# Ordering of the Vector and GpSimd halves of the low-part weight subtraction in the steady loop

A Trainium2 kernel in raw Bass, reviewed for correctness before it was run.

## The reference

~~~python
import numpy as np
import jax
import jax.numpy as jnp
def _softmax(x, axis=-1):
    return jax.nn.softmax(x, axis=axis)
def _gelu(x):
    return jax.nn.gelu(x, approximate=True)
def _silu(x):
    return jax.nn.silu(x)
def _sigmoid(x):
    return jax.nn.sigmoid(x)
def _layernorm(x, axis=-1, eps=1e-05):
    m = jnp.mean(x, axis=axis, keepdims=True)
    v = jnp.var(x, axis=axis, keepdims=True)
    return (x - m) / jnp.sqrt(v + eps)
def _scatter_add(tgt, idx, src, axis=0):
    return tgt.at[idx].add(src)
def _segment_sum(src, seg, n):
    return jax.ops.segment_sum(src, seg, n)
kernel_name = 'mk_adaln_ffn_d1_seqx_r2_3c370b'
def setup_inputs(seed: int=0):
    np.random.seed(seed)
    _w = jnp.asarray
    def _rec_inputs():
        import jax
        import jax.numpy as jnp
        _rk = jax.random.key(seed)
        x = -0.0003929 + 0.9999 * jax.random.normal(jax.random.fold_in(_rk, 1), (128, 128, 512), jnp.float32)
        _lenS = 128 - jax.random.randint(jax.random.fold_in(_rk, 7), (128,), 0, max(1, 128 // 4) + 1, jnp.int32)
        _lenS2 = 128 - jax.random.randint(jax.random.fold_in(_rk, 8), (128,), 0, max(1, 128 // 4) + 1, jnp.int32)
        itok_B_0_63 = jax.random.randint(jax.random.fold_in(_rk, 11), (128,), 0, 64, jnp.int32)
        return (x, itok_B_0_63)
    x, itok_B_0_63 = _rec_inputs()
    def _L0_cond_setup():
        import jax, jax.numpy as jnp
        import numpy as np
        NUM_CATEGORIES = 64
        INPUT_DIM = 512
        HIDDEN_DIM = 512
        B = 128
        S = 64
        key = jax.random.key(seed)
        kx, kc, kw = jax.random.split(key, 3)
        x = jax.random.normal(kx, (B, S, INPUT_DIM), dtype=jnp.float32)
        cat_ids = jax.random.randint(kc, (B,), 0, NUM_CATEGORIES, dtype=jnp.int32)
        W = 0.02 * jax.random.normal(kw, (NUM_CATEGORIES, INPUT_DIM, HIDDEN_DIM), dtype=jnp.float32)
        b = jnp.zeros((NUM_CATEGORIES, HIDDEN_DIM), dtype=jnp.float32)
        return {'x': x, 'cat_ids': cat_ids, 'W': W, 'b': b}
    _L0_cond_all = _L0_cond_setup()
    _L0_cond_in = {k: v for k, v in _L0_cond_all.items() if k in ('W', 'b')}
    del _L0_cond_all
    def _L0_ffn_setup():
        import jax, jax.numpy as jnp
        import numpy as np
        EPS = 1e-08
        key = jax.random.key(seed)
        kx, kw = jax.random.split(key)
        x = jax.random.normal(kx, (8, 2048, 512), dtype=jnp.float32)
        weight = jax.random.normal(kw, (512, 512), dtype=jnp.float32) * (1.0 / np.sqrt(512))
        return {'x': x, 'weight': weight}
    _L0_ffn_all = _L0_ffn_setup()
    _L0_ffn_in = {k: v for k, v in _L0_ffn_all.items() if k in ('weight',)}
    del _L0_ffn_all
    return {'x': x, 'itok_B_0_63': itok_B_0_63, 'L0_cond_W': _L0_cond_in['W'], 'L0_cond_b': _L0_cond_in['b'], 'L0_ffn_weight': _L0_ffn_in['weight']}
def reference(x, itok_B_0_63, L0_cond_W, L0_cond_b, L0_ffn_weight):
    import jax
    import jax.numpy as jnp
    def _L0_cond_ref(x, cat_ids, W, b):
        import jax, jax.numpy as jnp
        import numpy as np
        NUM_CATEGORIES = 64
        INPUT_DIM = 512
        HIDDEN_DIM = 512
        B = 128
        S = 64
        selected_W = W[cat_ids]
        selected_b = b[cat_ids]
        out = jnp.einsum('bsd,bdh->bsh', x, selected_W) + selected_b[:, None, :]
        return out
    def _L0_ffn_ref(x, weight):
        import jax, jax.numpy as jnp
        import numpy as np
        EPS = 1e-08
        w_scale = jnp.mean(jnp.abs(weight)) + EPS
        u = weight / w_scale
        w_quant = u + jax.lax.stop_gradient(jnp.clip(jnp.round(u), -1.0, 1.0) - u)
        a_scale = jnp.max(jnp.abs(x), axis=-1, keepdims=True) + EPS
        z = jnp.clip(x / a_scale * 127.0, -128.0, 127.0)
        a_quant = z + jax.lax.stop_gradient(jnp.round(z) - z)
        y = jnp.einsum('bsi,oi->bso', a_quant, w_quant)
        y = y * (w_scale * a_scale / 127.0)
        return y
    x = x + _L0_ffn_ref(_L0_cond_ref(x, itok_B_0_63, L0_cond_W, L0_cond_b), L0_ffn_weight)
    return x
_drawn_inputs = setup_inputs
def setup_inputs(seed=0):
    import zlib
    import numpy as np
    out = dict(_drawn_inputs(seed))
    spreads = {'L0_cond_b': (0.0, 0.1)}
    factors = {}
    for name, (base, spread) in spreads.items():
        noise = np.random.default_rng([zlib.crc32(name.encode()), seed]).standard_normal(out[name].shape)
        drawn = base * np.exp(spread * noise) if base else spread * noise
        out[name] = jnp.asarray(drawn.astype(out[name].dtype))
    for name, factor in factors.items():
        out[name] = (out[name] * factor).astype(out[name].dtype)
    return out
~~~

## The kernel before

This version passed the check below.

~~~python
import concourse.bass as bass
from concourse import mybir
from contextlib import ExitStack
F32 = mybir.dt.float32
F32R = mybir.dt.float32r
BF16 = mybir.dt.bfloat16
I32 = mybir.dt.int32
ALU = mybir.AluOpType
ACT = mybir.ActivationFunctionType
AX = mybir.AxisListType
P = 128
EPS = 1e-8
LEVELS = 127.0
ROUNDER = 1.5 * 2.0**23
NEW, W_OFFSET, BIAS_OFFSET, CATEGORY, COLUMNS = 0, 1, 2, 3, 4
def adaln_ffn(nc, x, itok, cond_w, cond_b, ffn_w, out):
    B, S, D = x.shape
    C, _, H = cond_w.shape
    O = ffn_w.shape[0]
    assert B == P and S == P and ffn_w.shape[1] == H and O == D
    KD, KH, KO = D // P, H // P, O // P
    U = 8
    W_RING, BIAS_RING, XT_RING, OUT_RING, Q_RING, PS_RING, STAT_RING = 4, 8, 4, 4, 2, 2, 4
    W_AHEAD, X_AHEAD, MM2_BEHIND = 3, 2, 2
    BUSY = (0, 11, 0)
    W_FREE = KD * H
    QUARTER = W_FREE // 4
    ACT_COLUMNS = W_FREE // 2
    POOL_COLUMNS = W_FREE // 2
    ctx = ExitStack()
    with ctx:
        def sb(name, shape, dt=F32):
            return ctx.enter_context(nc.sbuf_tensor("sb_" + name, shape, dt))
        def sem(name):
            return ctx.enter_context(nc.semaphore(name))
        w_raw = sb("w_raw", [P, W_RING * W_FREE])
        w_hi = sb("w_hi", [P, W_RING * W_FREE], F32R)
        w_lo = sb("w_lo", [P, W_RING * W_FREE], F32R)
        bias = sb("bias", [P, BIAS_RING * H])
        x_in = sb("x_in", [P, U, D])
        xT_hi = sb("xT_hi", [P, XT_RING, D], F32R)
        xT_lo = sb("xT_lo", [P, XT_RING, D], F32R)
        a_rounded = sb("a_rounded", [P, Q_RING, H])
        a_int = sb("a_int", [P, Q_RING, H], BF16)
        aT = sb("aT", [P, Q_RING, H], BF16)
        y_out = sb("y_out", [P, OUT_RING, O])
        absmax = sb("absmax", [P, STAT_RING])
        a_step = sb("a_step", [P, STAT_RING])
        a_inv = sb("a_inv", [P, STAT_RING])
        y_scale = sb("y_scale", [P, STAT_RING])
        ident = sb("ident", [P, P])
        ident_bf = sb("ident_bf", [P, P], BF16)
        ones = sb("ones", [P, P])
        rounder = sb("rounder", [P, 1])
        free_index = sb("free_index", [P, P])
        part_index = sb("part_index", [P, 1])
        cat_row_i = sb("cat_row_i", [P, B], I32)
        cat_col_i = sb("cat_col_i", [P, 1], I32)
        cat_row = sb("cat_row", [P, B])
        cat_col = sb("cat_col", [P, 1])
        key_row = sb("key_row", [P, B])
        key_col = sb("key_col", [P, 1])
        key_below = sb("key_below", [P, B])
        cat_below = sb("cat_below", [P, B])
        first_ids = sb("first_ids", [1, 3], I32)
        n_below = sb("n_below", [P, 1])
        rank = sb("rank", [P, 1])
        is_first = sb("is_first", [P, 1], BF16)
        later_cat = sb("later_cat", [P, B], BF16)
        place = sb("place", [P, B], BF16)
        cat_col_bf = sb("cat_col_bf", [P, 1], BF16)
        part_index_bf = sb("part_index_bf", [P, 1], BF16)
        n_cats_below = sb("n_cats_below", [P, 1], I32)
        slots = sb("slots", [P, 2], I32)
        w_offset_col = sb("w_offset_col", [P, 1], BF16)
        bias_offset_col = sb("bias_offset_col", [P, 1], BF16)
        table = sb("table", [1, B, COLUMNS], I32)
        element_table = sb("element_table", [1, B], I32)
        ffn_abs = sb("ffn_abs", [P, KO * H], BF16)
        ffn_raw = sb("ffn_raw", [P, KO, H])
        ffn_sum = sb("ffn_sum", [P, 1])
        w_scale = sb("w_scale", [P, 1])
        w_inv = sb("w_inv", [P, 1])
        ffn_plus = sb("ffn_plus", [P, KO, H], BF16)
        ffn_minus = sb("ffn_minus", [P, KO, H], BF16)
        ffn_tern = sb("ffn_tern", [P, KO, H], BF16)
        ffnT = sb("ffnT", [P, KH, O], BF16)
        marks = sb("marks", [P, 8])
        def ps(name, dt=F32):
            return ctx.enter_context(nc.psum_tensor("ps_" + name, [P, 512], dt))
        xT_ps = [ps(f"xT{n}") for n in range(PS_RING)]
        cond_ps = [ps(f"cond{n}") for n in range(PS_RING)]
        y_ps = [ps(f"y{n}") for n in range(PS_RING)]
        aT_ps = [ctx.enter_context(nc.psum_tensor(f"ps_aT{n}", [P, 1024], BF16)) for n in range(PS_RING)]
        cat_row_loaded = sem("cat_row_loaded")
        cat_col_loaded = sem("cat_col_loaded")
        ffn_loaded = sem("ffn_loaded")
        x_loaded = [sem(f"x_loaded{n}") for n in range(U)]
        w_loaded = [sem(f"w_loaded{n}") for n in range(U)]
        stored = [sem(f"stored{n}") for n in range(OUT_RING)]
        consts_done = sem("consts_done")
        start_dve = sem("start_dve")
        first_there = sem("first_there")
        placed = sem("placed")
        offsets_there = sem("offsets_there")
        ffn_summed = sem("ffn_summed")
        ffn_ternary = sem("ffn_ternary")
        table_done = sem("table_done")
        elements_done = sem("elements_done")
        counts_mm_done = sem("counts_mm_done")
        elements_mm_done = sem("elements_mm_done")
        table_mm_done = sem("table_mm_done")
        ffn_sum_mm_done = sem("ffn_sum_mm_done")
        ffn_T_done = sem("ffn_T_done")
        ffn_T_moved = sem("ffn_T_moved")
        ffn_T_moved_dve = sem("ffn_T_moved_dve")
        banks_opened = sem("banks_opened")
        start_hi_done = sem("start_hi_done")
        start_lo_done = sem("start_lo_done")
        pool_w_done = sem("pool_w_done")
        xT_done = sem("xT_done")
        x_hi_done = sem("x_hi_done")
        dve_hi_done = sem("dve_hi_done")
        x_lo_done = sem("x_lo_done")
        bias_seeded = sem("bias_seeded")
        cond_mm_done = sem("cond_mm_done")
        absmax_done = sem("absmax_done")
        a_step_done = sem("a_step_done")
        a_inv_done = sem("a_inv_done")
        y_scale_done = sem("y_scale_done")
        a_rounded_done = sem("a_rounded_done")
        a_taken = sem("a_taken")
        a_int_done = sem("a_int_done")
        aT_done = sem("aT_done")
        aT_moved = sem("aT_moved")
        y_mm_done = sem("y_mm_done")
        y_done = sem("y_done")
        cond_w_v = cond_w.rearrange("c (k p) h -> c p k h", p=P)
        block = ctx.enter_context(nc.Block())
        def row_of(eng, step, first, n):
            _, values = nc.values_load_multi_w_load_instructions(
                table[0:1, bass.ds(step, 1), first:first + n].rearrange("a s c -> a (s c)"),
                engines=[eng.engine], skip_runtime_bounds_check_because=
                "the table's entries are clamped or ranks among 128 when it is computed")
            return values
        def bounded(eng, value, most):
            return nc.s_assert_within(value, 0, most, skip_runtime_bounds_check_because=
                                      "the table's entries are clamped categories, ranks and slots")
        def element_of(eng, step):
            _, (element,) = nc.values_load_multi_w_load_instructions(
                element_table[0:1, bass.ds(step, 1)], engines=[eng.engine],
                skip_runtime_bounds_check_because="the elements of the table are ranks among 128")
            return bounded(eng, element, B - 1)
        def w_slot(eng, step):
            new, offset = row_of(eng, step, NEW, 2)
            return bounded(eng, new, 1), bounded(eng, offset, (W_RING - 1) * W_FREE)
        def over_steps(eng, body):
            for u in range(U):
                body(0, u, True, False)
            with eng.Fori(1, B // U - 1) as group:
                r0 = eng.snap(group * U)
                for u in range(U):
                    body(r0, u, False, False)
            for u in range(U):
                body(B - U, u, False, True)
        @block.sync
        def _(sp):
            sp.dma_start(cat_row_i[:, :], itok.rearrange("(a b) -> a b", a=1).to_broadcast([P, B])).then_inc(cat_row_loaded, 16)
            sp.dma_start(cat_col_i[:, :], itok.rearrange("(p a) -> p a", a=1)).then_inc(cat_col_loaded, 16)
            sp.dma_start(ffn_raw[:, :, :], ffn_w.rearrange("(k p) h -> p k h", p=P)).then_inc(ffn_loaded, 16)
            def store(step, u):
                element = element_of(sp, step)
                sp.dma_start(out[bass.ds(element, 1), :, :].rearrange("a s o -> (a s) o"),
                             y_out[:, u % OUT_RING, :]).then_inc(stored[u % OUT_RING], 16)
            def load_x(element, u):
                sp.dma_start(x_in[:, u, :],
                             x[bass.ds(element, 1), :, :].rearrange("a s d -> (a s) d")).then_inc(x_loaded[u], 16)
            def load_w(category, w_offset, bias_offset, u):
                sp.dma_start(
                    w_raw[:, bass.ds(w_offset, W_FREE)].rearrange("p (k h) -> p k h", k=KD),
                    cond_w_v[bass.ds(category, 1), :, :, :].rearrange("c p k h -> (c p) k h"),
                ).then_inc(w_loaded[u], 16)
                sp.dma_start(bias[:, bass.ds(bias_offset, H)],
                             cond_b[bass.ds(category, 1), :].to_broadcast([P, H])).then_inc(w_loaded[u], 16)
            sp.wait_ge(first_there, 1)
            _, (category, _, element) = nc.values_load_multi_w_load_instructions(
                first_ids[0:1, 0:3], engines=[sp.engine], skip_runtime_bounds_check_because=
                "a clamped category, and an element among 128")
            load_x(bounded(sp, element, B - 1), 0)
            load_w(bounded(sp, category, C - 1), 0, 0, 0)
            sp.wait_ge(elements_done, 1)
            for step in (1, 2):
                load_x(element_of(sp, step), step)
            sp.wait_ge(table_done, 1)
            def body(r0, u, first, last):
                r = r0 + u
                if not first:
                    sp.wait_ge(y_done, r - (U - 1))
                    store(r - U, u)
                if first and u == 0:
                    return
                new, w_offset, bias_offset, category = row_of(sp, r, NEW, 4)
                new = bounded(sp, new, 1)
                w_offset = bounded(sp, w_offset, (W_RING - 1) * W_FREE)
                bias_offset = bounded(sp, bias_offset, (BIAS_RING - 1) * H)
                category = bounded(sp, category, C - 1)
                with sp.If(new > 0):
                    if first and u >= W_RING:
                        if u - W_RING < W_AHEAD:
                            sp.wait_ge(start_lo_done, u - W_RING + KD - 1)
                            sp.wait_ge(pool_w_done, u - W_RING + 1)
                        else:
                            sp.wait_ge(absmax_done, u - W_RING - W_AHEAD + 2)
                    if not first or u - W_RING >= W_AHEAD:
                        sp.wait_ge(a_int_done, r - W_RING - W_AHEAD + 2)
                    load_w(category, w_offset, bias_offset, u)
                with sp.Else():
                    sp.sem_inc(w_loaded[u], 32)
                if not first or u >= 3:
                    load_x(element_of(sp, r), u)
            over_steps(sp, body)
            for u in range(U):
                sp.wait_ge(y_done, B - U + u + 1)
                store(B - U + u, u)
            for n in range(OUT_RING):
                sp.wait_ge(stored[n], 16 * (B // OUT_RING))
        @block.gpsimd
        def _(pool):
            pool.memset(ident[:, :], 1.0).then_inc(consts_done, 1)
            pool.memset(ones[:, :], 1.0).then_inc(consts_done, 1)
            pool.memset(rounder[:, :], ROUNDER).then_inc(consts_done, 1)
            pool.iota(free_index[:, :], [[1, P]], base=0, channel_multiplier=0,
                      allow_small_or_imprecise_dtypes=True).then_inc(consts_done, 1)
            pool.iota(part_index[:, :], [[1, 1]], base=0, channel_multiplier=1,
                      allow_small_or_imprecise_dtypes=True).then_inc(consts_done, 1)
            pool.wait_ge(consts_done, 5)
            pool.affine_select(out=ident[:, :], in_=ident[:, :], compare_op=ALU.is_equal, fill=0.0,
                               base=0, pattern=[[-1, P]], channel_multiplier=1).then_inc(consts_done, 1)
            def w_low(offset, n=POOL_COLUMNS):
                return pool.tensor_tensor(w_lo[:, bass.ds(offset, n)], w_raw[:, bass.ds(offset, n)],
                                          w_hi[:, bass.ds(offset, n)].bitcast(F32), ALU.subtract)
            pool.wait_ge(start_hi_done, KD)
            w_low((KD - 1) * H, H).then_inc(pool_w_done, 1)
            pool.wait_ge(table_done, 1)
            for step in (1, 2):
                new, offset = w_slot(pool, step)
                with pool.If(new > 0):
                    pool.wait_ge(start_hi_done, KD + step)
                    w_low(offset)
                pool.memset(marks[:, step:step + 1], 0.0).then_inc(pool_w_done, 1)
            def body(r0, u, first, last):
                r = r0 + u
                pool.wait_ge(a_rounded_done, r + 1)
                pool.sem_inc(a_taken, 1)
                pool.tensor_scalar(a_int[:, u % Q_RING, :], a_rounded[:, u % Q_RING, :],
                                   -ROUNDER, 1.0, ALU.add, ALU.mult).then_inc(a_int_done, 1)
                if not last or u + W_AHEAD < U:
                    new, offset = w_slot(pool, r + W_AHEAD)
                    with pool.If(new > 0):
                        pool.wait_ge(x_hi_done, r + X_AHEAD + 1)
                        w_low(offset)
            over_steps(pool, body)
        @block.scalar
        def _(act):
            def w_high(offset, n=W_FREE):
                return act.activation(w_hi[:, bass.ds(offset, n)], w_raw[:, bass.ds(offset, n)], ACT.Copy)
            def x_high(step, u):
                act.wait_ge(xT_done, step + 1)
                act.activation(xT_hi[:, u % XT_RING, :], xT_ps[u % PS_RING][:, :], ACT.Copy).then_inc(x_hi_done, 1)
            def bias_slot(step):
                (bias_offset,) = row_of(act, step, BIAS_OFFSET, 1)
                return bounded(act, bias_offset, (BIAS_RING - 1) * H)
            def seed(bias_offset, u):
                act.activation(cond_ps[u % PS_RING][:, :], bias[:, bass.ds(bias_offset, H)],
                               ACT.Copy).then_inc(bias_seeded, 1)
            act.wait_ge(consts_done, 3)
            act.activation(marks[:, 1:2], rounder[:, :], ACT.Abs)
            act.wait_ge(elements_mm_done, 1)
            act.activation(element_table[:, :], y_ps[1][0:1, 0:B], ACT.Copy).then_inc(elements_done, 1)
            act.wait_ge(ffn_loaded, 16)
            act.activation(ffn_abs[:, :], ffn_raw[:, :, :].rearrange("p k h -> p (k h)"), ACT.Abs,
                           accum_out=ffn_sum[:, 0:1]).then_inc(ffn_summed, 1)
            x_high(0, 0)
            act.wait_ge(w_loaded[0], 32)
            w_high(0, H).then_inc(start_hi_done, 1)
            act.wait_ge(banks_opened, PS_RING)
            seed(0, 0)
            for k in range(1, KD):
                w_high(k * H, H).then_inc(start_hi_done, 1)
            x_high(1, 1)
            act.wait_ge(table_done, 1)
            def start_high(step):
                new, offset = w_slot(act, step)
                with act.If(new > 0):
                    act.wait_ge(w_loaded[step], 32)
                    w_high(offset)
                act.activation(marks[:, 2 + step:3 + step], rounder[:, :], ACT.Copy).then_inc(start_hi_done, 1)
            start_high(1)
            bias_offset = bias_slot(1)
            act.wait_ge(w_loaded[1], 32)
            seed(bias_offset, 1)
            half = KH // PS_RING
            act.wait_ge(ffn_T_done, 1)
            act.activation(ffnT[:, 0:half, :].rearrange("p k o -> p (k o)"), aT_ps[0][:, 0:half * O],
                           ACT.Copy).then_inc(ffn_T_moved, 1)
            start_high(2)
            def body(r0, u, first, last):
                r = r0 + u
                if not last or u + PS_RING < U:
                    bias_offset = bias_slot(r + PS_RING)
                if not last or u + W_AHEAD < U:
                    new, offset = w_slot(act, r + W_AHEAD)
                    n = (u + W_AHEAD) % U
                    with act.If(new > 0):
                        act.wait_ge(w_loaded[n], (r + W_AHEAD - n) * (32 // U) + 32)
                        if not first or u:
                            act.wait_ge(cond_mm_done, r)
                        w_high(offset, ACT_COLUMNS)
                if not last or u + X_AHEAD < U:
                    if not first or u >= XT_RING - X_AHEAD:
                        act.wait_ge(cond_mm_done, r + X_AHEAD - XT_RING + 1)
                    x_high(r + X_AHEAD, (u + X_AHEAD) % U)
                def move(step, u):
                    act.wait_ge(aT_done, step + 1)
                    if not first or u >= Q_RING:
                        act.wait_ge(y_mm_done, step - Q_RING + 1)
                    act.activation(aT[:, u % Q_RING, :], aT_ps[u % PS_RING][:, 0:H], ACT.Copy).then_inc(aT_moved, 1)
                if not first or u:
                    move(r - 1, (u - 1) % U)
                if not first or u >= Q_RING:
                    act.wait_ge(a_int_done, r - Q_RING + 1)
                act.wait_ge(a_inv_done, r + 1)
                act.activation(a_rounded[:, u % Q_RING, :], cond_ps[u % PS_RING][:, :], ACT.Identity,
                               bias=rounder[:, 0:1], scale=a_inv[:, u % STAT_RING:u % STAT_RING + 1]).then_inc(a_rounded_done, 1)
                if last and u == U - 1:
                    move(r, u)
                if not last or u + PS_RING < U:
                    act.wait_ge(a_rounded_done, r + 1)
                    seed(bias_offset, (u + PS_RING) % U)
            over_steps(act, body)
        @block.vector
        def _(dve):
            begun = [0]
            def begin(instruction):
                begun[0] += 1
                instruction.then_inc(start_dve, 1)
            def done():
                dve.wait_ge(start_dve, begun[0])
            dve.wait_ge(cat_row_loaded, 16)
            begin(dve.tensor_scalar(cat_row[:, :], cat_row_i[:, :], 0.0, float(C - 1), ALU.max, ALU.min))
            dve.wait_ge(consts_done, 6)
            done()
            begin(dve.scalar_tensor_tensor(key_row[:, :], cat_row[:, :], float(B), free_index[:, :], ALU.mult, ALU.add))
            begin(dve.tensor_reduce(first_ids[0:1, 0:1], cat_row[0:1, :], AX.X, ALU.min))
            done()
            begin(dve.tensor_reduce(first_ids[0:1, 1:2], key_row[0:1, :], AX.X, ALU.min))
            done()
            dve.tensor_scalar(first_ids[0:1, 2:3], first_ids[0:1, 1:2], B - 1, None, ALU.bitwise_and).then_inc(first_there, 1)
            dve.wait_ge(cat_col_loaded, 16)
            begin(dve.tensor_scalar(cat_col[:, :], cat_col_i[:, :], 0.0, float(C - 1), ALU.max, ALU.min))
            done()
            begin(dve.scalar_tensor_tensor(key_col[:, :], cat_col[:, :], float(B), part_index[:, :], ALU.mult, ALU.add))
            begin(dve.tensor_scalar(cat_below[:, :], cat_row[:, :], cat_col[:, 0:1], None, ALU.is_lt))
            begin(dve.tensor_scalar(later_cat[:, :], cat_row[:, :], cat_col[:, 0:1], None, ALU.is_gt))
            done()
            begin(dve.tensor_copy(cat_col_bf[:, :], cat_col[:, :]))
            begin(dve.tensor_copy(part_index_bf[:, :], part_index[:, :]))
            begin(dve.tensor_scalar(key_below[:, :], key_row[:, :], key_col[:, 0:1], None, ALU.is_lt))
            begin(dve.tensor_reduce(n_below[:, :], cat_below[:, :], AX.X, ALU.add))
            done()
            begin(dve.tensor_reduce(rank[:, :], key_below[:, :], AX.X, ALU.add))
            done()
            begin(dve.tensor_tensor(is_first[:, :], rank[:, :], n_below[:, :], ALU.is_equal))
            dve.tensor_scalar(place[:, :], free_index[:, :], rank[:, 0:1], None, ALU.is_equal).then_inc(placed, 1)
            dve.wait_ge(counts_mm_done, 1)
            begin(dve.tensor_copy(n_cats_below[:, :], xT_ps[0][:, 0:1]))
            done()
            begin(dve.tensor_scalar(slots[:, 0:1], n_cats_below[:, :], W_RING - 1, None, ALU.bitwise_and))
            begin(dve.tensor_scalar(slots[:, 1:2], n_cats_below[:, :], BIAS_RING - 1, None, ALU.bitwise_and))
            done()
            begin(dve.tensor_scalar(w_offset_col[:, :], slots[:, 0:1], float(W_FREE), None, ALU.mult))
            dve.tensor_scalar(bias_offset_col[:, :], slots[:, 1:2], float(H), None, ALU.mult).then_inc(offsets_there, 1)
            begin(dve.tensor_copy(ident_bf[:, :], ident[:, :]))
            dve.wait_ge(table_mm_done, 1)
            dve.tensor_copy(table[:, :, :].rearrange("a b c -> a (b c)"), cond_ps[0][0:1, :]).then_inc(table_done, 1)
            dve.wait_ge(ffn_sum_mm_done, 1)
            begin(dve.tensor_scalar(w_scale[:, :], y_ps[0][:, 0:1], 1.0 / (O * H), EPS, ALU.mult, ALU.add))
            done()
            begin(dve.reciprocal(w_inv[:, :], w_scale[:, :]))
            done()
            begin(dve.tensor_scalar(ffn_plus[:, :, :], ffn_raw[:, :, :], w_inv[:, 0:1], 0.5, ALU.mult, ALU.is_gt))
            def w_low(offset, at=POOL_COLUMNS, n=W_FREE - POOL_COLUMNS):
                at = offset + at
                return dve.tensor_tensor(w_lo[:, bass.ds(at, n)], w_raw[:, bass.ds(at, n)],
                                         w_hi[:, bass.ds(at, n)].bitcast(F32), ALU.subtract)
            def x_low(step, u):
                dve.wait_ge(x_hi_done, step + 1)
                n = u % XT_RING
                dve.tensor_tensor(xT_lo[:, n, :], xT_ps[u % PS_RING][:, :], xT_hi[:, n, :].bitcast(F32),
                                  ALU.subtract).then_inc(x_lo_done, 1)
            x_low(0, 0)
            for k in range(KD - 1):
                dve.wait_ge(start_hi_done, k + 1)
                w_low(0, k * H, H).then_inc(start_lo_done, 1)
            begin(dve.tensor_scalar(ffn_minus[:, :, :], ffn_raw[:, :, :], w_inv[:, 0:1], -0.5, ALU.mult, ALU.is_lt))
            done()
            dve.tensor_tensor(ffn_tern[:, :, :], ffn_plus[:, :, :], ffn_minus[:, :, :], ALU.subtract).then_inc(ffn_ternary, 1)
            x_low(1, 1)
            for step in (1, 2):
                new, offset = w_slot(dve, step)
                with dve.If(new > 0):
                    dve.wait_ge(start_hi_done, KD + step)
                    w_low(offset)
                dve.memset(marks[:, 4 + step:5 + step], 0.0).then_inc(start_lo_done, 1)
            def result(step, u, first):
                dve.wait_ge(y_mm_done, step + 1)
                dve.wait_ge(y_scale_done, step + 1)
                if not first or u >= OUT_RING:
                    dve.wait_ge(stored[u % OUT_RING], (step - u % OUT_RING) * (16 // OUT_RING))
                dve.scalar_tensor_tensor(y_out[:, u % OUT_RING, :], y_ps[u % PS_RING][:, :],
                                         y_scale[:, u % STAT_RING:u % STAT_RING + 1], x_in[:, u, :],
                                         ALU.mult, ALU.add).then_inc(y_done, 1)
            def body(r0, u, first, last):
                r = r0 + u
                s = u % STAT_RING
                if not last or u + W_AHEAD < U:
                    new, w_offset = w_slot(dve, r + W_AHEAD)
                dve.wait_ge(cond_mm_done, r + 1)
                dve.tensor_reduce(absmax[:, s:s + 1], cond_ps[u % PS_RING][:, :], AX.X, ALU.max,
                                  apply_absolute_value=True).then_inc(absmax_done, 1)
                dve.wait_ge(absmax_done, r + 1)
                dve.tensor_scalar(a_step[:, s:s + 1], absmax[:, s:s + 1], EPS, 1.0 / LEVELS,
                                  ALU.add, ALU.mult).then_inc(a_step_done, 1)
                dve.wait_ge(a_step_done, r + 1)
                dve.reciprocal(a_inv[:, s:s + 1], a_step[:, s:s + 1]).then_inc(a_inv_done, 1)
                dve.tensor_tensor(y_scale[:, s:s + 1], a_step[:, s:s + 1], w_scale[:, :],
                                  ALU.mult).then_inc(y_scale_done, 1)
                if not last or u + X_AHEAD < U:
                    x_low(r + X_AHEAD, (u + X_AHEAD) % U)
                if not first or u >= MM2_BEHIND:
                    result(r - MM2_BEHIND, (u - MM2_BEHIND) % U, first)
                elif u == 0:
                    half = KH // PS_RING
                    dve.wait_ge(ffn_T_done, 2)
                    dve.tensor_copy(ffnT[:, half:KH, :].rearrange("p k o -> p (k o)"),
                                    aT_ps[1][:, 0:half * O]).then_inc(ffn_T_moved_dve, 1)
                if not last or u + W_AHEAD < U:
                    n = (u + W_AHEAD) % U
                    with dve.If(new > 0):
                        dve.wait_ge(w_loaded[n], (r + W_AHEAD - n) * (32 // U) + 32)
                        dve.tensor_copy(w_hi[:, bass.ds(w_offset + ACT_COLUMNS, W_FREE - ACT_COLUMNS)],
                                        w_raw[:, bass.ds(w_offset + ACT_COLUMNS, W_FREE - ACT_COLUMNS)]).then_inc(dve_hi_done, 1)
                        dve.wait_ge(dve_hi_done, r + 1)
                        dve.wait_ge(x_hi_done, r + X_AHEAD + 1)
                        w_low(w_offset)
                    with dve.Else():
                        dve.sem_inc(dve_hi_done, 1)
            over_steps(dve, body)
            for u in range(U - MM2_BEHIND, U):
                result(B - U + u, u, False)
        @block.tensor
        def _(pe):
            pe.wait_ge(placed, 1)
            pe.matmul(xT_ps[0][:, 0:1], later_cat[:, :], is_first[:, :], start=True, stop=True).then_inc(counts_mm_done, 1)
            pe.matmul(y_ps[1][0:1, 0:B], part_index_bf[:, 0:1], place[:, :], start=True, stop=True).then_inc(elements_mm_done, 1)
            table_ps = cond_ps[0][0:1, :].rearrange("a (b c) -> a b c", c=COLUMNS)
            pe.matmul(table_ps[:, :, NEW], is_first[:, 0:1], place[:, :], start=True, stop=False, skip_group_check=True)
            pe.matmul(table_ps[:, :, CATEGORY], cat_col_bf[:, 0:1], place[:, :], start=False, stop=False, skip_group_check=True)
            pe.wait_ge(offsets_there, 1)
            pe.matmul(table_ps[:, :, W_OFFSET], w_offset_col[:, 0:1], place[:, :], start=False, stop=False, skip_group_check=True)
            pe.matmul(table_ps[:, :, BIAS_OFFSET], bias_offset_col[:, 0:1], place[:, :], start=False, stop=True,
                      skip_group_check=True).then_inc(table_mm_done, 1)
            def x_transpose(step, u):
                pe.wait_ge(x_loaded[u], (step - u) * (16 // U) + 16)
                for k in range(KD):
                    last = pe.transpose(xT_ps[u % PS_RING][:, k * P:(k + 1) * P], x_in[:, u, k * P:(k + 1) * P], ident[:, :])
                last.then_inc(xT_done, 1)
            pe.wait_ge(table_done, 1)
            for n in range(PS_RING):
                for k in range(H // P):
                    opening = pe.matmul(cond_ps[n][:, k * P:(k + 1) * P], place[:, :], place[:, :],
                                        start=(k == 0), stop=(k == H // P - 1), skip_group_check=True)
                opening.then_inc(banks_opened, 1)
            pe.wait_ge(ffn_summed, 1)
            pe.matmul(y_ps[0][:, 0:1], ones[:, :], ffn_sum[:, :], start=True, stop=True).then_inc(ffn_sum_mm_done, 1)
            def keep_busy(n):
                for _ in range(n):
                    pe.matmul(y_ps[1][:, 0:B], place[:, :], place[:, :], start=True, stop=True)
            keep_busy(BUSY[0])
            x_transpose(0, 0)
            keep_busy(BUSY[1])
            x_transpose(1, 1)
            keep_busy(BUSY[2])
            def ffn_transpose():
                pe.wait_ge(ffn_ternary, 1)
                half = KH // PS_RING
                for k in range(KH):
                    for o in range(KO):
                        at = (k % half) * O + o * P
                        last = pe.transpose(aT_ps[k // half][:, at:at + P],
                                            ffn_tern[:, o, k * P:(k + 1) * P], ident_bf[:, :])
                    if k % half == half - 1:
                        last.then_inc(ffn_T_done, 1)
            def body(r0, u, first, last):
                r = r0 + u
                def second_product(step, u):
                    pe.wait_ge(aT_moved, step + 1)
                    if not first or u >= PS_RING:
                        pe.wait_ge(y_done, step - PS_RING + 1)
                    for k in range(KH):
                        last_mm = pe.matmul(y_ps[u % PS_RING][:, :], aT[:, u % Q_RING, k * P:(k + 1) * P],
                                            ffnT[:, k, :], start=(k == 0), stop=(k == KH - 1))
                    last_mm.then_inc(y_mm_done, 1)
                def a_transpose(step, u):
                    if first and step == 0:
                        pe.wait_ge(ffn_T_moved, 1)
                    elif first and step == 1:
                        pe.wait_ge(ffn_T_moved_dve, 1)
                    pe.wait_ge(a_int_done, step + 1)
                    if not first or u >= PS_RING:
                        pe.wait_ge(aT_moved, step - PS_RING + 1)
                    for k in range(KH):
                        last_t = pe.transpose(aT_ps[u % PS_RING][:, k * P:(k + 1) * P],
                                              a_int[:, u % Q_RING, k * P:(k + 1) * P], ident_bf[:, :])
                    last_t.then_inc(aT_done, 1)
                _, offset = w_slot(pe, r)
                def x_ahead():
                    pe.wait_ge(x_lo_done, r + X_AHEAD - PS_RING + 1)
                    x_transpose(r + X_AHEAD, (u + X_AHEAD) % U)
                start = first and u == 0
                if not start and (not last or u + X_AHEAD < U):
                    x_ahead()
                pe.wait_ge(x_lo_done, r + 1)
                if first and 0 < u < W_AHEAD:
                    pe.wait_ge(start_lo_done, KD - 1 + u)
                    pe.wait_ge(pool_w_done, u + 1)
                pe.wait_ge(bias_seeded, r + 1)
                n = u % XT_RING
                for k in range(KD):
                    if start and k < KD - 1:
                        pe.wait_ge(start_lo_done, k + 1)
                    elif start:
                        pe.wait_ge(pool_w_done, 1)
                    x_hi_k = xT_hi[:, n, k * P:(k + 1) * P]
                    x_lo_k = xT_lo[:, n, k * P:(k + 1) * P]
                    w_hi_k = w_hi[:, bass.ds(offset + k * H, H)]
                    w_lo_k = w_lo[:, bass.ds(offset + k * H, H)]
                    ps_cond = cond_ps[u % PS_RING][:, :]
                    pe.matmul(ps_cond, x_hi_k, w_hi_k, start=False, stop=False, skip_group_check=True)
                    pe.matmul(ps_cond, x_hi_k, w_lo_k, start=False, stop=False, skip_group_check=True)
                    last_mm = pe.matmul(ps_cond, x_lo_k, w_hi_k, start=False, stop=(k == KD - 1), skip_group_check=True)
                last_mm.then_inc(cond_mm_done, 1)
                if start:
                    x_ahead()
                    ffn_transpose()
                if not first or u >= 1:
                    a_transpose(r - 1, (u - 1) % U)
                if not first or u >= MM2_BEHIND:
                    second_product(r - MM2_BEHIND, (u - MM2_BEHIND) % U)
                if last and u == U - 1:
                    second_product(r - 1, u - 1)
                    a_transpose(r, u)
                    second_product(r, u)
            over_steps(pe, body)
def kernel(x, itok_B_0_63, L0_cond_W, L0_cond_b, L0_ffn_weight):
    import numpy as np
    import concourse.bacc as bacc
    from concourse.bass_utils import run_bass_kernel_spmd
    nc = bacc.Bacc("TRN2", target_bir_lowering=False, num_devices=1)
    arrays, args = {}, []
    given = {"x": x, "itok": itok_B_0_63, "cond_w": L0_cond_W, "cond_b": L0_cond_b, "ffn_w": L0_ffn_weight}
    for name, a in given.items():
        a = np.ascontiguousarray(a)
        arrays[name] = a
        args.append(nc.dram_tensor(name, a.shape, mybir.dt.from_np(a.dtype), kind="ExternalInput").ap())
    out = nc.dram_tensor("out", x.shape, mybir.dt.float32, kind="ExternalOutput").ap()
    adaln_ffn(nc, *args, out)
    return run_bass_kernel_spmd(nc, [arrays], core_ids=[0]).results[0]["out"]
~~~

## The change

The low part of each new category's weights, `w_raw - w_hi`, is split in two. GpSimd does the first half of the columns and the Vector engine does the second. Both subtractions read two SBUF tensors, so the change runs them one after the other instead of letting them contend for the SBUF port the two engines share. A new semaphore, `dve_w_done`, counts Vector's half once per step, whether or not the category is new, and GpSimd waits for its own step's count before starting.

~~~diff
--- before.py
+++ after.py
@@ -120,8 +120,9 @@
         pool_w_done = sem("pool_w_done")
         xT_done = sem("xT_done")
         x_hi_done = sem("x_hi_done")
         dve_hi_done = sem("dve_hi_done")
+        dve_w_done = sem("dve_w_done")
         x_lo_done = sem("x_lo_done")
         bias_seeded = sem("bias_seeded")
         cond_mm_done = sem("cond_mm_done")
         absmax_done = sem("absmax_done")
@@ -256,9 +257,9 @@
                                    -ROUNDER, 1.0, ALU.add, ALU.mult).then_inc(a_int_done, 1)
                 if not last or u + W_AHEAD < U:
                     new, offset = w_slot(pool, r + W_AHEAD)
                     with pool.If(new > 0):
-                        pool.wait_ge(x_hi_done, r + X_AHEAD + 1)
+                        pool.wait_ge(dve_w_done, r + 1)
                         w_low(offset)
             over_steps(pool, body)
         @block.scalar
         def _(act):
@@ -424,8 +425,10 @@
                 r = r0 + u
                 s = u % STAT_RING
                 if not last or u + W_AHEAD < U:
                     new, w_offset = w_slot(dve, r + W_AHEAD)
+                if (not first or u) and (not last or u - 1 + W_AHEAD < U):
+                    dve.wait_ge(dve_w_done, r)
                 dve.wait_ge(cond_mm_done, r + 1)
                 dve.tensor_reduce(absmax[:, s:s + 1], cond_ps[u % PS_RING][:, :], AX.X, ALU.max,
                                   apply_absolute_value=True).then_inc(absmax_done, 1)
                 dve.wait_ge(absmax_done, r + 1)
@@ -451,11 +454,12 @@
                         dve.tensor_copy(w_hi[:, bass.ds(w_offset + ACT_COLUMNS, W_FREE - ACT_COLUMNS)],
                                         w_raw[:, bass.ds(w_offset + ACT_COLUMNS, W_FREE - ACT_COLUMNS)]).then_inc(dve_hi_done, 1)
                         dve.wait_ge(dve_hi_done, r + 1)
                         dve.wait_ge(x_hi_done, r + X_AHEAD + 1)
-                        w_low(w_offset)
+                        w_low(w_offset).then_inc(dve_w_done, 1)
                     with dve.Else():
                         dve.sem_inc(dve_hi_done, 1)
+                        dve.sem_inc(dve_w_done, 1)
             over_steps(dve, body)
             for u in range(U - MM2_BEHIND, U):
                 result(B - U + u, u, False)
         @block.tensor
~~~

## The check

The check is the build for the chip, then a run in the instruction-level simulator with its race detector on. The run must end, and the outputs must be finite and agree with the reference within bounds. The ways it can end:

A. it passes
B. a data race: two accesses to the same memory (SBUF, PSUM or DRAM) that nothing orders, a PSUM bank conflict among them
C. a semaphore race: a wait that different increments can meet, or an increment or clear that is not ordered with a wait and can change what the wait sees
D. deadlock or hang: instructions wait on each other for ever, whether the build finds the cycle, the simulator stops, or the run times out
E. NaN or inf turns up in an output or on the way
F. wrong values: finite, but they differ from the reference by more than the check allows
G. a read of memory that was never written or still holds another tile's data, or an access out of bounds
H. the build refuses the kernel: no space, an operand or instruction that the hardware rules do not allow, or a check of the builder such as low-precision accumulation
I. the chip stops the program with an error

## The review, before the run

**Pool's inputs (least trusted place).** `pool.wait_ge(dve_w_done, r + 1)` replaces the direct wait on `x_hi_done`. Pool's half reads `w_hi` columns written by ACT's `w_high(offset, ACT_COLUMNS)`.
- Through DVE, the chain is ACT `w_high`, `x_high(r+2)`, then DVE's `dve.wait_ge(x_hi_done, r + X_AHEAD + 1)`, DVE's `w_low`, `dve_w_done`, Pool.
- Directly, Pool begins the step with `pool.wait_ge(a_rounded_done, r + 1)`. ACT issues `a_rounded(r)` after `w_high` for step r+3. Pool is therefore ordered behind the write even without the new semaphore.
- `w_raw` is covered too, because ACT waited for `w_loaded[n]` before its `w_high`.

**Counts of `dve_w_done`.** DVE adds one per step whenever `not last or u + W_AHEAD < U`: steps 0 to 119, then 120 to 124, which is 125 in all. Both branches add one, so step r leaves r+1. Pool waits under the same guard and the same `new`, read from the same table row. Its largest wait is 125 at r = 124, which is met.

**Increment order.** The `If` branch increments when `w_low` completes. The `Else` branch increments from the sequencer and, with no wait between them, could overtake a running `w_low`. The new `dve.wait_ge(dve_w_done, r)` at the top of the next step is one such wait: step r-1 has landed before step r can increment.
- First group, u = 0: skipped, because there is no earlier step.
- Each Fori group, u = 0: waits for 8·group, which the previous step delivered.
- Last group, u = 0: -1 + 3 < 8, so it waits for 120, which step 119 delivered.
- Last group, u = 5: waits for 125, which u = 4 delivered. At u = 6, 5 + 3 = 8 and the wait is rightly dropped.

No wait can be met by a different set of increments.

**Deadlock.**
- Pool step r needs DVE step r to finish its `w_low`.
- DVE step r first runs `result(r-2)`, which needs PE body r, whose `a_transpose(r-1)` needs `a_int(r-1)`.
- Pool issues `a_int(r-1)` before its own step r-1 `w_low`, so this needs only Pool's step r-2 subtraction, hence DVE step r-2. The chain goes strictly backwards.
- `x_high(r+2)` in ACT body r comes before `move(r-1)`, so DVE's `x_hi_done` wait does not loop through Pool.
- SP's load for step r+3 needs `a_int_done` ≥ r-2 and `y_done` ≥ r-4, both from earlier steps.
- At step 0, DVE waits for `cond_mm_done` 1, `ffn_T_done` 2, `w_loaded[3]` 32 and `x_hi_done` 3. None depends on Pool's loop `w_low`.

**Consumers of Pool's later half.** PE does not wait for it by name in the steady loop. Before product q, PE body q-1 ran `a_transpose(q-2)`, which waits for `a_int_done` ≥ q-1. That `a_int` follows Pool's step q-3 `w_low`, the one for step q, on Pool's in-order queue. Delaying `w_low` delays `a_int` with it. Product 3 is covered by `a_int(1)`; products 1 and 2 keep their explicit `pool_w_done` waits.

**Reuse of ring slots.**
- `w_raw`: a slot's earlier category starts at or before q-4, so its subtraction ran at Pool step q-7 or earlier. SP waits for `a_int_done` ≥ q-5, so `a_int(q-6)` is done and that subtraction with it.
- `w_hi`: ACT at step r waits for `cond_mm_done` ≥ r. That implies `a_int(r-3)`, hence Pool's step r-4 read.
- `w_lo`: Pool writes after `a_rounded(r)`, hence after product r. The slot's last reader is at or before r-1.
- The two engines' column halves are disjoint: each is `W_FREE // 2`.

**Other points found safe.** DVE's own read-after-write on `w_hi` keeps its `dve_hi_done` wait; the Trainium skill's VectorE page says same-engine order alone would not be enough. No PSUM access moved. Arithmetic, shapes and dtypes are unchanged. One extra semaphore brings the count to roughly 60, of the 256 on the core, of which some are reserved. Waits on register-held r are already used elsewhere. The Trainium skill's SBUF page supports the motive: a GpSimd op that reads SBUF contends with a Vector op that has two SBUF inputs.

Chances: A 94%, B 1.5%, C 1.5%, D 1.5%, E 0.2%, F 0.5%, G 0.3%, H 0.4%, I 0.1%.

Forecast: A

## The result

The version passed the check.

## An earlier try

An earlier version of this change deadlocked:

~~~text
DeadlockException: Deadlock detected!
simulate(): machine quiescent with 6 timeline(s) still parked — deadlock:
  core 0 I-1351: parked on SemWait { wait: SyncWait { sync_type: semaphore, id: 160, ant_name: Some("y_done"), wait_mode: sem_ge_imm, wait_value: Some(125), wait_reg: None }, receive_overhead_ns: 0 }
  core 0 I-1984: parked on SemWait { wait: SyncWait { sync_type: semaphore, id: 154, ant_name: Some("a_rounded_done"), wait_mode: sem_ge_imm, wait_value: Some(127), wait_reg: None }, receive_overhead_ns: 8 }
  core 0 I-2982: parked on SemWait { wait: SyncWait { sync_type: semaphore, id: 152, ant_name: Some("a_inv_done"), wait_mode: sem_ge_imm, wait_value: Some(127), wait_reg: None }, receive_overhead_ns: 8 }
  core 0 I-2984: parked on DeviceAcquire { device: Engine { engine: Activation, component: WAIT_STAGE }, role: OTHER, parts: DeviceParts { mask: 65535, mode: 0 } }
  core 0 I-4043: parked on SemWait { wait: SyncWait { sync_type: semaphore, id: 146, ant_name: Some("dve_w_done"), wait_mode: sem_ge_imm, wait_value: Some(126), wait_reg: None }, receive_overhead_ns: 11 }
[cut]
~~~

From that version to this one:

~~~diff
--- before.py
+++ after.py
@@ -426,7 +426,7 @@
                 s = u % STAT_RING
                 if not last or u + W_AHEAD < U:
                     new, w_offset = w_slot(dve, r + W_AHEAD)
-                if not first or u:
+                if (not first or u) and (not last or u - 1 + W_AHEAD < U):
                     dve.wait_ge(dve_w_done, r)
                 dve.wait_ge(cond_mm_done, r + 1)
                 dve.tensor_reduce(absmax[:, s:s + 1], cond_ps[u % PS_RING][:, :], AX.X, ALU.max,
~~~

## Which parts matter

Each of these was run through the same check:

- the change without its part at lines 260 to 260 (from `pool.wait_ge(x_hi_done, r + X_AHEAD + 1)`) of the kernel before: passed the check
- the change without its part at lines 455 to 458 (from `w_low(w_offset)`) of the kernel before: deadlocked ("DeadlockException: Deadlock detected! / simulate(): machine quiescent with 22 timeline(s) still parked — deadlock: /   core 0 I-1464: parked on SemWait { wait: SyncWait { sync_type: semaphore, id: 154, ant_name: Some("a_rounded_done"), wait_mode: sem_ge_imm, wait_value: Some(2), wait_reg: None }, receive_overhead_ns: 8 }")

## Why

**The count of `dve_w_done`.** Vector (DVE) adds to it only under `if not last or u + W_AHEAD < U:`. With `U` 8 and `W_AHEAD` 3, steps 0 to 119 add one each, and the last group adds for u = 0 to 4, steps 120 to 124. The total is 125, one per step, because both the `If` and the `Else` branch add one.

The wait at the top of the next step asks for `r`, so its guard must describe step r-1. `u - 1 + W_AHEAD < U` does that. At u = 5 it holds and the wait for 125 is met. At u = 6, 5 + 3 is 8, so no wait is made.

**The slip that breaks it.** The earlier try had only `if not first or u:`, so step 126 waited for 126 when 125 was the most there could be. The tool shows that wait parked: `dve_w_done`, `wait_value: Some(126)`.

In code order the wait stands ahead of step 126's `reciprocal`, which would bring `a_inv_done` to 127. ACT needs that value before `a_rounded(126)`, and the parked waits on `a_inv_done` 127 and `a_rounded_done` 127 fit. The store of step 124 needs `y_done` 125. That comes from `result(r - MM2_BEHIND, ...)` in step 126, also behind the parked wait. The diff from that try to this version is this guard alone, so the guard decides between hang and pass.

**The increments.** With the part at lines 455 to 458 left out, nothing adds to `dve_w_done`. Step 1 of Vector then waits for 1 for ever, before its `reciprocal`, so `a_inv_done` stays at 1 and `a_rounded_done` cannot reach 2. The one waiter printed for that run is on `a_rounded_done` 2, which agrees.

**Pool's inputs.** Pool reads the first half of `w_hi`, which ACT writes. Through the new wait the order is ACT's `w_high`, then `x_high(r+2)`, then Vector's `dve.wait_ge(x_hi_done, r + X_AHEAD + 1)`, then its `w_low`, then Pool. With Pool's wait put back to `x_hi_done`, the version also passed. Waiting for Vector is therefore not needed to pass this check; the version passed with either wait. That `a_rounded_done` alone would order Pool follows from ACT's code order, but it was not run.

**Pool's output.** Pool's half now starts later, and in the steady loop PE has no wait that names it. Product q needs Pool's step q-3 `w_low`. PE body q-1 ran `a_transpose(q-2)` earlier, behind `pe.wait_ge(a_int_done, step + 1)`, and Pool issues `a_int(q-2)` after step q-3's `w_low`. A later start therefore delays PE as well. The margin is exactly one Pool step: with a lead of 2, the needed `w_low` would follow `a_int(q-2)` in Pool's code and that wait would no longer cover it (not run).

**No cycle.** Pool at step r waits for Vector's `w_low` of step r. Vector reaches that through `result(r-2)` and PE's `a_transpose(r-1)`, which needs `a_int(r-1)`. Pool issues `a_int(r-1)` before its own `w_low` of step r-1, so the chain goes back in steps.

**Not settled.** No run leaves out the wait at the top of Vector's step, so whether the `Else` increment really needs it is not shown. No timing is shown either.

## On a chip

The simulator's pass leaves open whether PE may take the completion of Pool's `a_int` as proof that Pool's preceding `w_low` has landed on all eight cores; the Trainium skill's GPSIMD page says consecutive Pool instructions are not a barrier between cores, but nothing shown tests this use, which the earlier kernel already had. Whether running the two halves in turn saves time on the shared port is likewise not shown.

## The review in hindsight

The forecast was right. The deciding step was the count: "which is 125 in all", followed by "At u = 6, 5 + 3 = 8 and the wait is rightly dropped." The earlier try hung at exactly that place, with the wait for 126 still there.

The review also said Pool was ordered "even without the new semaphore". The run with Pool's old `x_hi_done` wait restored passed. That supports the part that Pool does not need Vector's count, though not the stronger part that `a_rounded_done` alone is enough.

The claim that the `Else` increment "could overtake a running `w_low`" rests on reasoning; no run without the wait at the top of the step is shown. No step of the review is contradicted by the evidence.

## What to carry to other kernels

When a semaphore is raised under a guard that switches off in the last trips, give a wait for the previous trip's value the guard of that previous trip, and compare the largest wait with the total of increments. Here 125 increments against a wait for 126 hung the kernel two steps before its end, after every earlier step of Vector's loop had run. When a wait is added on an engine whose data the waiter does not read, as Pool's wait on Vector was here, the increments still have to reach each value waited for, whichever branch is taken.
